# A change to a kernel

A Trainium2 kernel in raw Bass. Each change is traced through the code before it is run; then its result is given, and at the end why.

## The inputs

The reference program's inputs, by name, type and shape:

~~~text
x: float32 [16, 256, 256]
ctx_1024: float32 [16, 77, 256]
g_xattn: float32 [2]
g_ffn: float32 [2]
L0_xattn_Wq: float32 [256, 256]
L0_xattn_bq: float32 [256]
L0_xattn_Wk: float32 [256, 256]
L0_xattn_bk: float32 [256]
L0_xattn_Wv: float32 [256, 256]
L0_xattn_bv: float32 [256]
L0_xattn_Wo: float32 [256, 256]
L0_xattn_bo: float32 [256]
L0_ffn_w_gate: float32 [768, 256]
L0_ffn_w_up: float32 [768, 256]
L0_ffn_w_down: float32 [256, 768]
L1_xattn_Wq: float32 [256, 512]
L1_xattn_Wk: float32 [256, 512]
L1_xattn_Wv: float32 [256, 512]
L1_xattn_Wo: float32 [512, 256]
L1_xattn_bo: float32 [256]
L1_ffn_W_exp: float32 [256, 1024]
L1_ffn_b_exp: float32 [1024]
L1_ffn_up_weights: float32 [10, 512, 2, 2]
L1_ffn_up_bias: float32 [1024]
L1_ffn_down_weights: float32 [10, 512, 2, 2]
L1_ffn_W_con: float32 [1024, 256]
L1_ffn_b_con: float32 [256]
L1_ffn_down_bias: float32 [256]
~~~

## The kernel

This version passes the check below. Parts that the changes do not touch are left out, as marked.

~~~python
import math
from contextlib import ExitStack
import concourse.bass as bass
from concourse import mybir
# ... lines 5 to 10 stand in the diff
AX = mybir.AxisListType
P = 128
D = 256
DC = D // P
B = 16
T = 256
TT = T // P
S = 77
NT = B * TT
LN_EPS = 1e-5
BLOCK = 32
ACT_MAX = 32767.0
TINY = 1e-12
GT = 512
GTT = GT // P
HID0 = 768
HID1 = 1024
def three_passes(nc, out, w_hi, w_lo, m_hi, m_lo, start, stop):
    nc.tensor.matmul(out, w_hi, m_hi, start=start, stop=False)
    nc.tensor.matmul(out, w_hi, m_lo, start=False, stop=False)
    return nc.tensor.matmul(out, w_lo, m_hi, start=False, stop=stop)
def free_semaphores(nc, sems):
    nc.clear_and_free_semaphores(sems)
    nc.all_engine_barrier()
def quantise_weights(dve, w, code, scale, i, k, step, done):
    n = code.shape[1]
    flat = w[:, bass.ds(i * n, n)].rearrange("p (n k) -> p n k", k=BLOCK)
    cv = code[:].rearrange("p (n k) -> p n k", k=BLOCK)
    def per_block(j):
        return scale[:, j, :].unsqueeze(2).to_broadcast([P, n // BLOCK, BLOCK])
    if k > 0:
        dve.wait_ge(step, 5 * i + k)
    if k == 0:
        dve.tensor_reduce(scale[:, 0, :], flat, AX.X, ALU.max, apply_absolute_value=True).then_inc(step, 1)
    elif k == 1:
        dve.tensor_scalar(scale[:, 1, :], scale[:, 0, :], 1.0 / 7.0, TINY, ALU.mult, ALU.max).then_inc(step, 1)
    elif k == 2:
        dve.reciprocal(scale[:, 2, :], scale[:, 1, :]).then_inc(step, 1)
    elif k == 3:
        dve.tensor_tensor(cv, flat, per_block(2), ALU.mult).then_inc(step, 1)
# ... lines 51 to 54 left out
def stacked_attention(nc, env, wqkv, wo, bq, bk, bv, gbias, gate, picks, ctx_t, x_in):
# ... lines 56 to 77 left out
    with ctx:
        def sb(name, shape, dt=F32):
            return ctx.enter_context(nc.sbuf_tensor(f"a0_{name}", shape, dt))
        def sem(name):
            sems.append(nc.alloc_semaphore(f"a0_{name}"))
            return sems[-1]
# ... lines 84 to 150 left out
        def ln_normalise(act, b):
            act.wait_ge(ln_nmr, b + 1)
            for t in range(TT):
                last = act.activation(xn[:, t, :], xtile(b, t), ACT.Identity, bias=nmr[:, t:t + 1],
                                      scale=rstd[:, t:t + 1])
# ... lines 156 to 229 left out
        def load_ffn(sp):
            for n, w in enumerate(("w_gate", "w_up")):
# ... lines 232 to 235 left out
        def wait_turn(eng, moved, each, b, par):
            if isinstance(b, int):
                eng.wait_ge(moved[par], (b // 2 + 1) * each)
            else:
                eng.wait_ge(moved[par], (b - par) * (each // 2) + each)
        def move_queries(sp, what, b, par):
# ... lines 242 to 254 left out
            elif what == "qw":
# ... lines 256 to 259 left out
                for part, q in enumerate((q_hi, q_lo)):
                    sp.dma_start(q_dram[par, part], q[:, par, :, :].bitcast(F32)).then_inc(q_stored[par], 16)
# ... lines 262 to 272 left out
        def round_query(act, what, b, par):
# ... lines 274 to 276 left out
            elif what == "q1":
# ... lines 278 to 280 left out
                for c in range(C):
                    last = act.activation(q_hi[:, par, c, :], T0[:, c * T:(c + 1) * T], ACT.Identity,
# ... lines 283 to 318 left out
        with setup:
            def tmp(name, shape, dt=F32):
                return setup.enter_context(nc.sbuf_tensor(f"a0_{name}", shape, dt))
            w_raw = tmp("w_raw", [P, DC, 3 * inner])
            wo_raw = tmp("wo_raw", [P, C, D])
            c_raw = tmp("c_raw", [P, DC, B * S])
            kv_hi, kv_lo = (x[:, 0:DC * 2 * inner].rearrange("p (c n) -> p c n", c=DC) for x in flat_d)
            bo_raw = tmp("bo_raw", [P, D])
            gate_raw = tmp("gate_raw", [P, 1])
            pick_raw = tmp("pick_raw", [HEADS, HEADS, SE])
# ... lines 329 to 336 left out
            KJ = [(i, c, n0, n) for i, (n0, n) in enumerate(KN) for c in range(C)]
# ... lines 338 to 342 left out
            w_of = {part: [kv[:, :, n * inner:(n + 1) * inner] if n < 2 else w[:] for n in range(3)]
                    for part, kv, w in (("hi", kv_hi, w_hi), ("lo", kv_lo, w_lo))}
# ... lines 345 to 347 left out
            def _(sp):
                for n, cols in enumerate(W_PARTS):
                    sp.dma_start(w_raw[:, :, cols], wqkv[:, cols].rearrange("(c p) n -> p c n", p=P),
                                 ).then_inc(w_in[n], 16)
                    if n == 0:
                        for i, (n0, nn) in enumerate(KN):
                            sp.dma_start(c_raw[:, :, n0:n0 + nn],
                                         ctx_t[:, n0:n0 + nn].rearrange("(c p) n -> p c n", p=P)).then_inc(c_in[i], 16)
                        load(sp, 0, 0)
                sp.dma_start(wo_raw[:], wo.rearrange("(c p) n -> p c n", p=P)).then_inc(o_in, 16)
                sp.dma_start(bo_raw[:], gbias).then_inc(small_in, 16)
                sp.dma_start(gate_raw[:], gate).then_inc(small_in, 16)
                sp.dma_start(pick_raw[:], picks).then_inc(small_in, 16)
                sp.dma_start(bqk[:, 0, :], bq).then_inc(small_in, 16)
                sp.dma_start(bqk[:, 1, :], bk).then_inc(small_in, 16)
                sp.dma_start(bv_all[:], bv).then_inc(small_in, 16)
                load(sp, 1, 1)
                sp.wait_ge(x_loaded[0], 16)
                load(sp, 2, 0)
                sp.dma_start(raw[:], late["wqkv"][:, 2 * inner1:3 * inner1].rearrange("(c p) n -> p c n", p=P),
                             ).then_inc(raw_in, 16)
                sp.wait_ge(k_cleared, 2)
                for part, (keys, ready) in enumerate(((k_hi, k_rounded), (k_lo, k_done))):
                    sp.wait_ge(ready, len(KJ))
                    sp.dma_start(keys_dram[part].rearrange("b r c s -> r b (c s)"),
                                 keys[:].bitcast(F32).rearrange("r b c s -> r b (c s)")).then_inc(kb_stored, 16)
                for what in ("qw", "k0", "qr", "k1"):
                    move_queries(sp, what, 0, 0)
            @block.gpsimd
            def _(pool):
                pool.memset(minus_half[:], -0.5).then_inc(ln_cleared, 1)
                pool.memset(eps[:], LN_EPS).then_inc(ln_cleared, 1)
                pool.memset(zero[:], 0.0).then_inc(ln_cleared, 1)
                pool.wait_ge(ln_cleared, 3)
                for keys in (k_hi, k_lo):
                    pool.memset(keys[:, :, :, S:SE].bitcast(F32), 0.0).then_inc(k_cleared, 1)
                pool.memset(pick[:].bitcast(F32), 0.0).then_inc(cleared, 1)
                pool.memset(kb[:].bitcast(F32), 0.0).then_inc(cleared, 1)
                pool.memset(mt[:].bitcast(F32), 0.0).then_inc(cleared, 1)
                ln_inverse(pool, 0)
                pool.memset(values[:], 0.0).then_inc(v_cleared, 1)
                pool.wait_ge(v_cleared, 1)
                pool.memset(values[:, :, :, d:DV], 1.0).then_inc(v_cleared, 1)
                ln_inverse(pool, 1)
                pool.wait_ge(kb_stored, 32)
                for n in range(NST):
                    pool.memset(v_stage[n][:, :, dv1 - 1:dv1], 1.0).then_inc(ones_made, 1)
                pool.wait_ge(raw_split, 1)
                pool.memset(v_stage[NST][:, :, dv1 - 1:dv1], 1.0).then_inc(ones_made, 1)
                ln_inverse(pool, 2)
            @block.scalar
            def _(act):
                for n, cols in enumerate(W_PARTS):
                    act.wait_ge(w_in[n], 16)
                    act.activation(w_of["hi"][n], w_raw[:, :, cols], ACT.Copy).then_inc(w_rounded, 1)
                    if n == 0:
                        for i, (n0, nn) in enumerate(KN):
# ... lines 405 to 414 left out
                for n, (_, c, n0, nn) in enumerate(KJ):
                    act.wait_ge(k_sum, n + 1)
                    act.activation(k_hi[:, n0 // S:(n0 + nn) // S, c, 0:S],
                                   k_banks[n % NKB][:, 0:nn].rearrange("p (b s) -> p b s", s=S), ACT.Identity,
# ... lines 419 to 434 left out
            def _(dve):
                for n, cols in enumerate(W_PARTS):
# ... lines 437 to 441 left out
                    if n == 0:
                        for i, (n0, nn) in enumerate(KN):
# ... lines 444 to 450 left out
                for n, (_, c, n0, nn) in enumerate(KJ):
# ... lines 452 to 458 left out
                for b in range(B):
                    if b in QUERY_AT:
                        split_query(dve, "xs", QUERY_AT.index(b), QUERY_AT.index(b))
                        ln_moments(dve, QUERY_AT.index(b) + 1, (QUERY_AT.index(b) + 1) % 2)
# ... lines 463 to 467 left out
                    if b - 3 in QUERY_AT:
                        split_query(dve, "qs", QUERY_AT.index(b - 3), QUERY_AT.index(b - 3))
# ... lines 470 to 475 left out
            def _(pe):
                pe.wait_ge(w_split, 1)
                for n, (i, c, n0, nn) in enumerate(KJ):
# ... lines 479 to 488 left out
                for b in range(B):
# ... lines 490 to 494 left out
                    if b in QUERY_AT:
                        pe.wait_ge(k_done, 1)
                        make_query(pe, "xt", QUERY_AT.index(b))
                    if b - 3 in QUERY_AT:
                        make_query(pe, "q0", QUERY_AT.index(b - 3))
                        make_query(pe, "q1", QUERY_AT.index(b - 3))
# ... lines 501 to 530 left out
        FT = HID0 // P
        FW_TURNS = [([(net * FT + m % FT, m // FT * P) for m in range(4 * k, 4 * k + 4)],
                     [first_ffn.w_all[:, net, part, :, :].rearrange("p c n -> p (c n)")[:, 4 * k * P:4 * (k + 1) * P]
                      for part in range(2)])
# ... lines 535 to 574 left out
        def slots(eng, order, step, early, opening, closing):
# ... lines 576 to 616 left out
            with eng.Fori(2, (B - 6) // 2) as j:
# ... lines 618 to 629 left out
        block = ctx.enter_context(nc.Block())
        @block.sync
        def _(sp):
            def step(what, b, par):
# ... lines 634 to 649 left out
                elif what[:3] == "key":
                    n = int(what[3:])
                    c, b0, nb = KEYS1[n]
                    for part, made in enumerate((k1_rounded, k1_done)):
                        sp.wait_ge(made, n + 1)
                        sp.dma_start(late["k_dram"][:, part, c, b0 * S:(b0 + nb) * S],
                                     k_stage[n % NKS][part][:, 0:nb * S].bitcast(F32),
# ... lines 657 to 675 left out
        def _(pool):
            def step(what, b, par):
                if what == "ln":
                    ln_inverse(pool, b)
                elif what == "xn":
                    add_bias(pool, b)
                elif what == "st1":
                    pool.wait_ge(n_stats, b + 1)
                    if not (isinstance(b, int) and b == 0):
                        pool.wait_ge(n_xn, b)
                    pool.tensor_tensor(nmean2[:], zero[:], mv2[:, :, 0], ALU.subtract)
                    pool.tensor_tensor(var2[:], mv2[:, :, 1], eps[:], ALU.add).then_inc(n_eps, 1)
                    pool.wait_ge(n_eps, b + 1)
                    pool.tensor_tensor(rstd2[:], var2[:], minus_half[:], ALU.pow).then_inc(n_rstd, 1)
                    pool.wait_ge(n_rstd, b + 1)
                    pool.tensor_tensor(nmr2[:], nmean2[:], rstd2[:], ALU.mult).then_inc(n_nmr, 1)
                    pool.tensor_tensor(env["rstd_all"][:, bass.ds(b * TT, TT)], rstd2[:], zero[:], ALU.add)
                    pool.tensor_tensor(env["nmr_all"][:, bass.ds(b * TT, TT)], nmean2[:], rstd2[:],
                                       ALU.mult).then_inc(n_kept, 1)
            for b in range(3):
                add_bias(pool, b)
            slots(pool, POOL_SLOT, step, POOL_EARLY, POOL_SLOT, POOL_LAST)
        @block.scalar
        def _(act):
            def step(what, b, par):
# ... lines 701 to 722 left out
                elif what in ("s0", "s1", "s2", "s3", "s4", "s5", "s6", "s7"):
# ... lines 724 to 727 left out
                    act.activation(prob[0:S, n % 4, :, :].rearrange("p a b -> p (a b)"), (S0, S1)[n % 2][0:S, :],
                                   ACT.Exp, scale=SCALE).then_inc(probs, 1)
# ... lines 730 to 746 left out
                elif what == "st2":
# ... lines 748 to 750 left out
                    for t in range(TT):
                        last = act.activation(xn2[:, t, :], xtile(b, t), ACT.Identity, bias=nmr2[:, t:t + 1],
                                              scale=rstd2[:, t:t + 1])
# ... lines 754 to 836 left out
        def _(pe):
            def step(what, b, par):
# ... lines 839 to 860 left out
                elif what[:4] == "turn":
# ... lines 862 to 869 left out
                    for k, (tile, col) in enumerate(FW_TURNS[n][0]):
# ... lines 871 to 955 left out
def late_tensors(nc, late):
# ... lines 957 to 960 left out
    shapes += [(f"rows_{part}", [P, DC, T], F32R) for part in ("hi", "lo")]
    shapes += [(f"wq_{part}", [P, DC, inner], F32R) for part in ("hi", "lo")]
    shapes += [(f"wo_{part}", [P, C, D], F32R) for part in ("hi", "lo")]
    shapes += [("kz0", [P, C, 2, S], F32R), ("values", [P, B, heads, dv], F32),
               ("rest", [P, heads * (S + S % 2)], F32)]
    used = B * per_batch - sum(math.prod(shape[1:]) for _, shape, _ in shapes)
    shapes.insert(0, ("gap", [P, used], F32R))
    for name, shape, _ in shapes[1:]:
# ... lines 969 to 976 left out
def late_attention(nc, env, gbias):
# ... lines 978 to 999 left out
    with ctx:
        def sb(name, shape, dt=F32, side="left"):
            return ctx.enter_context(nc.sbuf_tensor(f"a1_{name}", shape, dt, side=side))
        def sem(name):
            sems.append(nc.alloc_semaphore(f"a1_{name}"))
            return sems[-1]
# ... lines 1006 to 1058 left out
        def slots(eng, order, step, prepare=(), opening=None):
# ... lines 1060 to 1082 left out
            with eng.Fori(0, (B - 4) // 2) as j:
# ... lines 1084 to 1091 left out
        block = ctx.enter_context(nc.Block())
        @block.sync
        def _(sp):
            def step(what, b, par):
# ... lines 1096 to 1106 left out
                elif what == "kb":
# ... lines 1108 to 1118 left out
                    for part in range(2):
                        if part and isinstance(b, int) and b < 2:
                            sp.wait_ge(picked, b + 1)
                        for a in range(HPC):
                            for rows in (own[a], across[a])[0:2 - part]:
                                sp.dma_start(kb[rows, par, a, part, :, :].bitcast(F32),
                                             late["k_dram"][own[a], part, :, bass.ds(b * S, S)],
# ... lines 1126 to 1176 left out
        def _(act):
            def step(what, b, par):
                if what == "xn":
# ... lines 1180 to 1184 left out
                    for t in range(TT):
                        last = act.activation(xn[:, t, :], xtile(b, t), ACT.Identity, bias=nmr[:, t:t + 1],
                                              scale=rstd[:, t:t + 1])
# ... lines 1188 to 1226 left out
                elif what in ("s0", "s1", "s2", "s3"):
# ... lines 1228 to 1231 left out
                    act.activation(prob[0:S, n % 2, :, :].rearrange("p a b -> p (a b)"),
                                   (S0, S1)[n % 2][0:S, :], ACT.Exp, scale=SCALE).then_inc(probs, 1)
# ... lines 1234 to 1530 left out
def quantised_ffn(nc, env, gate, butterfly):
# ... lines 1532 to 1534 left out
    FT = HID0 // P
    G = NT * P // GT
    sems = []
    ctx = ExitStack()
    with ctx:
        def sb(name, shape, dt=F32):
            return ctx.enter_context(nc.sbuf_tensor(f"f0_{name}", shape, dt))
        def sem(name):
            sems.append(nc.alloc_semaphore(f"f0_{name}"))
            return sems[-1]
        scales = sb("scales", [P, 5])
        codes = sb("codes", [P, 5])
# ... lines 1547 to 1550 left out
        minus = sb("minus", [P, 1])
        amax = sb("amax", [P, 2, G, FT])
        SX, SG, SU, S2, SO = range(5)
# ... lines 1554 to 1556 left out
        hid = hid_stack.enter_context(nc.sbuf_tensor("f0_hid", [P, B, FT, T], F32, side="right"))
        HT = HID1 // P
# ... lines 1559 to 1562 left out
        GW = FT * NT * P // NG
# ... lines 1564 to 1571 left out
        NCH = 24
        CW = FT * NT * P // NCH
        NR = 3
        uback = [spent[0][:, n * CW:(n + 1) * CW].bitcast(F32) for n in range(NR)]
        u_flat = env["u_dram"].rearrange("p b f t -> p (b f t)")
        u_back = [sem(f"u_back{n}") for n in range(NR)]
        u_sent = [sem(f"u_sent{n}") for n in range(4)]
        def fetch_up(sp, i):
            sp.dma_start(uback[i % NR], u_flat[:, i * CW:(i + 1) * CW]).then_inc(u_back[i % NR], 16)
# ... lines 1581 to 1585 left out
        def scale_steps(dve, k, n, done):
# ... lines 1587 to 1597 left out
            dve.tensor_tensor(codes[:, ks], small[:, 0:n], unit[:, ks], ALU.mult).then_inc(done, 1)
            dve.wait_ge(done, 5)
        def top_stage(pool, y, own, pair, net, i, multiplied, added, at):
# ... lines 1601 to 1613 left out
            last.then_inc(multiplied, 1)
            pool.wait_ge(multiplied, at + 1)
            pool.tensor_tensor(y, own, pair, ALU.add).then_inc(added, 1)
            pool.wait_ge(added, at + 1)
        with ExitStack() as ph:
            def tmp(name, shape, dt=F32):
                return ph.enter_context(nc.sbuf_tensor(f"f0_{name}", shape, dt))
            sig = tmp("sig", [P, 2, GW])
            xn = sig[:].rearrange("p a n -> p (a n)")[:, 0:GTT * D].rearrange("p (t d) -> p t d", d=D)
            scode = tmp("scode", [P, 2, GW], U16)
            xcode = scode[:].rearrange("p a n -> p (a n)")[:, 0:GTT * D].bitcast(I16).rearrange("p (t d) -> p t d", d=D)
            xt_hi = tmp("xt_hi", [P, 2, DC, GT], F32R)
            xt_lo = tmp("xt_lo", [P, 2, DC, GT], F32R)
            NU = 4
            NC = 4
            GATES = G * FT
            ACT_SIGMA = list(range(1, NG, 2))
            def before(those, i):
                return sum(n < i for n in those)
            ubuf = tmp("ubuf", [P, NU, GT])
            gmax = tmp("gmax", [P, 2, GATES // 2])
            x_step = tmp("x_step", [P, NT])
            x_start = tmp("x_start", [P, NT])
            gcode = tmp("gcode", [P, NC, GW], I16)
            top = tmp("top", [P, 1])
            top_code = tmp("top_code", [P, 1], I16)
            top_sig = tmp("top_sig", [P, 1])
            top_scode = tmp("top_scode", [P, 1], U16)
# ... lines 1642 to 1657 left out
            z_parts = gcode[:].rearrange("p n k -> p (n k)")[:, 0:4 * HT * QW].bitcast(F32).rearrange(
                "p (n t d) -> p n t d", n=2, d=QW)
            ORDER = [G - 2, G - 1] + list(range(G - 2))
# ... lines 1661 to 1669 left out
            CHUNKS_AT = [FIRST_CHUNK + i * (GATES - FIRST_CHUNK) // NG for i in range(NG)]
# ... lines 1671 to 1674 left out
            def _(dve):
# ... lines 1676 to 1680 left out
                def up_max(u):
                    dve.wait_ge(stored, GATES + u + 2)
                    dve.tensor_reduce(amax[:, 1, u // FT, u % FT:u % FT + 2], ubuf[:, u % NU:u % NU + 2, :], AX.X,
                                      ALU.max, apply_absolute_value=True).then_inc(u_maxed, 1)
                def gate(i):
                    if i in ACT_SIGMA:
                        dve.wait_ge(act_scoded, ACT_SIGMA.index(i) + 1)
                    else:
# ... lines 1689 to 1693 left out
                        dve.wait_ge(scoded, i + 1 - before(ACT_SIGMA, i))
                    dve.tensor_tensor_reduce(out=gate_part(i), in0=gcode[:, i % NC, :], in1=scode[:, i % 2, :],
                                             scale=-1.0, scalar=0.0, op0=ALU.mult, op1=ALU.max,
# ... lines 1697 to 1701 left out
                dve.tensor_scalar(x_step[:], env["rstd_all"][:], codes[:, SX:SX + 1], None, ALU.mult).then_inc(x_scaled, 1)
                dve.tensor_scalar(x_start[:], env["nmr_all"][:], codes[:, SX:SX + 1], None, ALU.mult).then_inc(x_scaled, 1)
# ... lines 1704 to 1711 left out
                for g in range(G):
                    for f in range(FT):
# ... lines 1714 to 1716 left out
                        if f % 2:
                            dve.wait_ge(stored, m + 1)
                            for side, op in enumerate((ALU.max, ALU.min)):
# ... lines 1720 to 1722 left out
                dve.wait_ge(g_maxed, GATES)
                dve.wait_ge(stored, GATES)
# ... lines 1725 to 1731 left out
                dve.tensor_scalar(top_code[:], top[:], codes[:, SG:SG + 1], None, ALU.mult).then_inc(top_coded, 1)
                for u in range(GATES):
# ... lines 1734 to 1737 left out
                for i in chunks_after(GATES - 1):
# ... lines 1739 to 1744 left out
            def _(pe):
# ... lines 1746 to 1773 left out
                for k, g in enumerate(ORDER):
                    if k >= 2:
                        pe.wait_ge(x_back[k % 2], 32 * (k // 2))
                    for f in range(FT):
                        product(1, GATES + k * FT + f, f, k % 2)
# ... lines 1779 to 1782 left out
            def _(act):
                def encode(g, tiles=GTT):
                    if g > 0:
                        act.wait_ge(x_float, g)
                    for t in range(tiles):
                        n = g * GTT + t
                        last = act.activation(xcode[:, t, :], xres[:, n, :], ACT.Identity, bias=x_start[:, n:n + 1],
                                              scale=x_step[:, n:n + 1])
# ... lines 1791 to 1802 left out
                def sigmoid(i):
                    act.wait_ge(gcoded, i + 1)
                    if i >= 2:
                        if i - 2 in ACT_SIGMA:
                            act.wait_ge(act_scoded, ACT_SIGMA.index(i - 2) + 1)
                        else:
                            act.wait_ge(scoded, i - 1 - before(ACT_SIGMA, i - 2))
                    act.activation(sig[:, i % 2, :], gcode[:, i % NC, :], ACT.Sigmoid,
                                   scale=scales[:, SG:SG + 1]).then_inc(sig_ready, 1)
                    if i in ACT_SIGMA:
# ... lines 1813 to 1815 left out
                        act.activation(scode[:, i % 2, :], sig[:, i % 2, :], ACT.Copy,
                                       scale=65536.0).then_inc(act_scoded, 1)
                for n, saved in enumerate(env["first"].k_saved):
# ... lines 1819 to 1842 left out
                for u in range(GATES):
                    m = GATES + u
                    act.wait_ge(prods, m + 1)
                    if u >= NU:
                        act.wait_ge(u_sent[u % NU], 16 * (u // NU))
                        act.wait_ge(u_maxed, (u - NU) // 2 + 1)
                    act.activation(ubuf[:, u % NU, :], mm[m % 6][:, :], ACT.Copy).then_inc(stored, 1)
                    if u == FIRST_CHUNK + 1:
                        act.wait_ge(top_coded, 1)
                        act.activation(top_sig[:], top_code[:], ACT.Sigmoid,
                                       scale=scales[:, SG:SG + 1]).then_inc(top_sigged, 1)
# ... lines 1854 to 1856 left out
            def _(pool):
                pool.dma_start(top_coef[:], bf["top_coef"]).then_inc(coef_in, 16)
                pool.dma_start(z_top, bf["w_con"].rearrange("(t p) d -> p t d", p=P)).then_inc(z_in, 16)
                pool.wait_ge(paths_in, 16)
                for s in range(1, LOW):
                    for net in range(2):
                        if s > 1:
                            pool.wait_ge(composed[net], s - 1)
                        before = path(net, s - 1)
                        if net == 0:
                            now = path(net, s).rearrange("p t (b m) -> p t b m", b=2)
                            before = before.unsqueeze(2).to_broadcast([P, HT, 2, 1 << s])
                        else:
                            now = path(net, s).rearrange("p t (m b) -> p t m b", b=2)
                            before = before.unsqueeze(3).to_broadcast([P, HT, 1 << s, 2])
                        pool.tensor_tensor(now, before, now, ALU.mult).then_inc(composed[net], 1)
                stages = [(q, i) for q in range(4) for i in range(TOP)]
                pool.wait_ge(coef_in, 16)
                pool.wait_ge(z_in, 16)
                for n, (q, i) in enumerate(stages):
                    top_stage(pool, z_top[:, :, q * QW:(q + 1) * QW], z_parts[:, 0, :, :], z_parts[:, 1, :, :], 1, i,
                              z_mul, z_add, n)
                pool.wait_ge(t_scale, 5)
                for i in range(NG):
                    if i >= NC:
                        pool.wait_ge(gated, i + 1 - NC)
                    pool.tensor_scalar(gcode[:, i % NC, :], gate_part(i), codes[:, SG:SG + 1], 1.0, ALU.mult,
                                       ALU.mult).then_inc(gcoded, 1)
            @block.sync
            def _(sp):
                sp.dma_start(tg[:], gate).then_inc(g_in, 16)
                sp.dma_start(env["first"].tg[:], late["gate"]).then_inc(g_in, 16)
                sp.dma_start(paths, bf["low_paths"]).then_inc(paths_in, 16)
                for g in range(G - 2):
                    if g == PATH_GROUP - 2:
                        for net in range(2):
                            sp.wait_ge(composed[net], LOW - 1)
                        sp.dma_start(bf["blocks_dram"], paths[:, 2 * LOWEST:2 * LOWEST + 2 * HT * P]).then_inc(
                            blocks_stored, 16)
                    sp.wait_ge(xt_split, (g + 1) * DC)
                    for part, tile in enumerate((xt_hi, xt_lo)):
                        sp.dma_start(x_dram[g, part], tile[:, g % 2, :, :].bitcast(F32)).then_inc(x_saved[g % 2], 16)
                sp.wait_ge(z_add, 4 * TOP)
                sp.dma_start(bf["w2_dram"], z_top).then_inc(z_sent, 16)
                for u in range(GATES):
                    k, f = u // FT, u % FT
                    if f == 0 and 1 <= k < G - 1:
                        sp.wait_ge(prods, GATES + k * FT)
                        if k == 1:
                            for par in range(2):
                                sp.wait_ge(x_saved[par], 16 * (G - 2))
                        g, par = ORDER[k + 1], (k + 1) % 2
                        for part, tile in enumerate((xt_hi, xt_lo)):
                            sp.dma_start(tile[:, par, :, :].bitcast(F32), x_dram[g, part]).then_inc(x_back[par], 16)
                    sp.wait_ge(stored, GATES + u + 1)
                    g = ORDER[k]
                    sp.dma_start(env["u_dram"][:, 2 * g:2 * g + 2, f, :],
                                 ubuf[:, u % NU, :].rearrange("p (b t) -> p b t", t=T)).then_inc(u_sent[u % NU], 16)
                for i in range(NR):
                    written = ORDER.index(i * CW // (2 * FT * T)) * FT + FT
                    for n in range(NU):
                        sp.wait_ge(u_sent[n], 16 * ((written + NU - 1 - n) // NU))
                    fetch_up(sp, i)
        def part(i):
            return flat[:, i * CW:(i + 1) * CW]
        y = sb("y", [P, HT, D + 1])
        z = sb("z", [P, HT, D])
        blocks = sb("blocks", [P, 2, HT, P])
        blocks_in, y_in, z_in = sem("blocks_in"), sem("y_in"), sem("z_back")
        with ExitStack() as ph:
            def tmp(name, shape, dt=F32):
                return ph.enter_context(nc.sbuf_tensor(f"f0_{name}", shape, dt))
# ... lines 1929 to 1951 stand in the diff
                for i in range(NR, NCH):
                    u_in(i)
                    if i in (8, 10):
                        net = (i - 8) // 2
                        sp.dma_start(blocks[:, net, :, :].rearrange("p t m -> p (t m)"),
                                     bf["blocks_dram"][:, net * HID1:(net + 1) * HID1]).then_inc(blocks_in, 16)
                    if i in (12, 14):
                        half = slice((i - 12) // 2 * HT // 2, ((i - 12) // 2 + 1) * HT // 2)
                        sp.dma_start(y[:, half, :], bf["w_exp_t"].rearrange("(t p) d -> p t d", p=P)[:, half, :],
                                     ).then_inc(y_in, 16)
                    if i in (16, 18):
                        half = slice((i - 16) // 2 * HT // 2, ((i - 16) // 2 + 1) * HT // 2)
                        sp.dma_start(z[:, half, :], bf["w2_dram"][:, half, :]).then_inc(z_in, 16)
            @block.tensor
            def _(pe):
                pe.wait_ge(d_max, 1)
# ... lines 1968 to 1974 stand in the diff
                                         y[:, t, 0:D], start=True, stop=True)
                    last.then_inc(unit_prod, 1)
                for t in range(HT):
                    last = pe.matmul(unit_bank[HT // 2][:, t:t + 1], blocks[:, 0, t, :], y[:, t, D:D + 1], start=True,
                                     stop=True)
# ... lines 1980 to 1995 stand in the diff
                        act.activation(y[:, 2 * n:2 * n + 2, 0:D],
                                       unit_bank[n][:, :].rearrange("p (t d) -> p t d", d=D), ACT.Copy)
                    else:
                        act.activation(y[:, :, D], unit_bank[n][:, 0:HT], ACT.Copy)
                for n in range(len(u_sent)):
                    act.wait_ge(u_sent[n], 16 * GATES // len(u_sent))
                act.activation(tg[:], tg[:], ACT.Tanh)
                act.activation(env["first"].tg[:], env["first"].tg[:], ACT.Tanh)
                act.wait_ge(d_scale, 6)
                for i in range(NCH):
                    chunk(i)
                    if i >= UNITS_FROM:
                        unit(i - UNITS_FROM)
# ... lines 2009 to 2015 stand in the diff
                dve.tensor_reduce(small[:, 5:6], cmax[:, 0:NG + 1], AX.X, ALU.max)
                dve.tensor_reduce(small[:, 4:5], amax[:, 1, :, :].rearrange("p g f -> p (g f)"), AX.X,
                                  ALU.max).then_inc(d_max, 1)
                dve.wait_ge(d_all, 1)
# ... lines 2020 to 2043 stand in the diff
            HEADS, inner = late["heads"], late["inner"]
            C, DV = inner // P, inner // HEADS + 1
            def raw_of(name):
                at = {"wq": 0, "wo": DC * inner}[name]
                return late["raw"][:, at:at + DC * inner].rearrange("p (c n) -> p c n", c=C if name == "wo" else DC)
            NO = 3
            ocode = ph.enter_context(nc.sbuf_tensor("f0_ocode", [P, NO, FT, T], I16))
            POOL_CODES, ACT_CODES = [3, 5, 7], [10, 12, 14]
            DVE_CODES = [b for b in range(B) if b not in POOL_CODES + ACT_CODES]
            o_rooms = [[x[:, n * FT * T:(n + 1) * FT * T] for x in spent] for n in range(2)]
            o_rooms.append([late["gap"][:, n * FT * T:(n + 1) * FT * T] for n in range(2)])
            NB = len(o_rooms)
            o_hi, o_lo = ([room[n].rearrange("p (f t) -> p f t", f=FT) for room in o_rooms] for n in range(2))
            back = ph.enter_context(nc.sbuf_tensor("f0_back", [P, 1], F32))
            y_pair = ph.enter_context(nc.sbuf_tensor("f0_y_pair", [P, HT, D + 1], F32))
            first = env["first"]
            xn = y_pair[:, 0:TT, 0:D]
            xt_hi, xt_lo = late["rows_hi"][:], late["rows_lo"][:]
            unit_prod, unit_out = sem("z_unit_prod"), sem("z_unit_out")
            y_mul, y_own, y_add, y_stored, z_stored = (sem(x) for x in ("y_mul", "y_own", "y_add", "y_stored", "z_stored"))
            e_max, e_all, e_scale = sem("e_max"), sem("e_all"), sem("e_scale")
            o_rounded, o_split, down, e_added = (sem(x) for x in ("o_rounded", "o_split", "down", "e_added"))
            dve_coded, pool_coded, act_coded = (sem(x) for x in ("dve_coded", "pool_coded", "act_coded"))
            def wait_coded(eng, n):
                for coded, those in ((dve_coded, DVE_CODES), (pool_coded, POOL_CODES), (act_coded, ACT_CODES)):
                    if those[0] < n:
                        eng.wait_ge(coded, sum(b < n for b in those))
            l_in, l_rounded, l_split = ({x: sem(f"{x}_{y}") for x in ("wq", "wo")} for y in ("in", "rounded", "split"))
            block = ph.enter_context(nc.Block())
            ybank = [X0, X1, S0, S1]
            z_banks = [O0, O1, T1, T0]
            @block.gpsimd
            def _(pool):
                pool.wait_ge(e_scale, 6)
                for b in POOL_CODES:
                    pool.wait_ge(o_split, b + 1 - NO)
                    pool.tensor_scalar(ocode[:, b % NO, :, :], hid[:, b, :, :], codes[:, SO:SO + 1], 1.0, ALU.mult,
                                       ALU.mult).then_inc(pool_coded, 1)
                for i in range(TOP):
                    pool.wait_ge(y_own, HT * (i + 1))
                    for k in range(2):
                        tiles = slice(k * HT // 2, (k + 1) * HT // 2)
                        pool.tensor_tensor(y[:, tiles, :], y[:, tiles, :], y_pair[:, tiles, :],
                                           ALU.add).then_inc(y_add, 1)
                    if i == 0:
                        pool.memset(first.minus_half[:], -0.5).then_inc(first.cleared, 1)
                        pool.memset(first.eps[:], LN_EPS).then_inc(first.cleared, 1)
                        pool.memset(first.zero[:], 0.0).then_inc(first.cleared, 1)
                    if i == 1:
                        wait_coded(pool, late["kz0_free"])
                        pool.memset(late["kz0"][:].bitcast(F32), 0.0).then_inc(first.kz_cleared, 1)
                pool.wait_ge(first.cleared, 3)
                pool.wait_ge(first.ln_stats, 1)
                pool.tensor_tensor(first.nmean[:], first.zero[:], first.mv[:, :, 0], ALU.subtract)
                pool.tensor_tensor(first.var[:], first.mv[:, :, 1], first.eps[:], ALU.add).then_inc(first.ln_eps, 1)
                pool.wait_ge(first.ln_eps, 1)
                pool.tensor_tensor(first.rstd[:], first.var[:], first.minus_half[:], ALU.pow).then_inc(first.ln_rstd, 1)
                pool.wait_ge(first.ln_rstd, 1)
                pool.tensor_tensor(first.nmr[:], first.nmean[:], first.rstd[:], ALU.mult).then_inc(first.ln_nmr, 1)
# ... lines 2103 to 2132 left out
            def _(dve):
                dve.tensor_reduce(small[:, 4:5], cmax[:, NG + 1:NG + 1 + NCH], AX.X, ALU.max).then_inc(e_max, 1)
# ... lines 2135 to 2138 left out
                def code(b):
                    if b not in DVE_CODES:
# ... lines 2141 to 2143 left out
                    dve.tensor_scalar(ocode[:, b % NO, :, :], hid[:, b, :, :], codes[:, SO:SO + 1], None,
# ... lines 2145 to 2190 left out
            def _(act):
                def hi(b):
                    if b in ACT_CODES:
                        act.wait_ge(o_split, b + 1 - NO)
                        act.activation(ocode[:, b % NO, :, :], hid[:, b, :, :], ACT.Identity,
                                       scale=codes[:, SO:SO + 1]).then_inc(act_coded, 1)
                        act.wait_ge(act_coded, ACT_CODES.index(b) + 1)
                    elif b in POOL_CODES:
                        act.wait_ge(pool_coded, POOL_CODES.index(b) + 1)
                    else:
                        act.wait_ge(dve_coded, DVE_CODES.index(b) + 1)
# ... lines 2202 to 2215 left out
                def top(i, n):
                    t = n % HT
                    if n < HT:
                        if n == 0 and i > 0:
                            act.wait_ge(y_add, 2 * i)
                        act.activation(y_pair[:, t, :], y[:, t ^ (1 << i), :], ACT.Identity,
                                       scale=top_coef[:, 0, i, 1, t:t + 1]).then_inc(y_mul, 1)
                    else:
                        if n == HT:
                            act.wait_ge(y_mul, HT * (i + 1))
                        act.activation(y[:, t, :], y[:, t, :], ACT.Identity,
                                       scale=top_coef[:, 0, i, 0, t:t + 1]).then_inc(y_own, 1)
                for b in range(4, B + 2):
# ... lines 2229 to 2237 left out
                    if b == 14:
                        act.wait_ge(first.ln_nmr, 1)
                        for t in range(TT):
                            last = act.activation(xn[:, t, :], xres[:, t, :], ACT.Identity,
                                                  bias=first.nmr[:, t:t + 1], scale=first.rstd[:, t:t + 1])
# ... lines 2243 to 2292 left out
class FirstFfn:
    def __init__(self, nc, stack):
        FT = HID0 // P
        self.w_all = stack.enter_context(nc.sbuf_tensor("f0_w_all", [P, 2, 2, DC, HID0], F32R))
        self.d_hi, self.d_lo = (stack.enter_context(nc.sbuf_tensor(f"f0_d_{part}", [P, FT, D], F32R))
                                for part in ("hi", "lo"))
# ... lines 2299 to 2303 left out
        def sem(name):
            self.sems.append(nc.alloc_semaphore(f"a1_{name}"))
            return self.sems[-1]
# ... lines 2307 to 2317 left out
class NextFfn:
    def __init__(self, nc, stack, h_banks, w1_dram, w2_dram, up_bias, out_bias, gate):
# ... lines 2320 to 2322 left out
        def sem(name):
            self.sems.append(nc.alloc_semaphore(f"f1_{name}"))
            return self.sems[-1]
        HT = HID1 // P
# ... lines 2327 to 2349 left out
def butterfly_ffn(nc, env, out):
    xres, banks, ident = env["xres"], env["banks"], env["ident"]
    T0, T1, X0, X1, S0, S1, O0, O1 = banks
    HT = HID1 // P
    G = NT * P // GT
    sems = []
    ctx = ExitStack()
    with ctx:
        def sb(name, shape, dt=F32):
            return ctx.enter_context(nc.sbuf_tensor(f"f1_{name}", shape, dt))
        def sem(name):
            sems.append(nc.alloc_semaphore(f"f1_{name}"))
            return sems[-1]
# ... lines 2363 to 2379 left out
        def slots(eng, step):
# ... lines 2381 to 2396 left out
            with eng.Fori(1, (G - 2) // 2) as j:
# ... lines 2398 to 2401 left out
        block = ctx.enter_context(nc.Block())
# ... lines 2403 to 2444 left out
        def _(pool):
            def rest(g):
                pool.wait_ge(ln_xn, g + 1)
                for t in range(GTT):
                    x = xres[:, bass.ds(g * GTT + t, 1), :].rearrange("p o d -> p (o d)")
                    last = pool.tensor_tensor(x, x, gb[:], ALU.add)
                last.then_inc(biased, 1)
            pool.wait_ge(gb_ready, 1)
            rest(0)
            rest(1)
            with pool.Fori(2, G) as g:
                pool.wait_ge(ln_stats, g + 1)
                pool.tensor_tensor(var[:], mv[:, :, 1], eps[:], ALU.add).then_inc(ln_eps, 1)
                pool.wait_ge(ln_eps, g + 1)
                pool.tensor_tensor(rstd[:], var[:], minus_half[:], ALU.pow).then_inc(ln_rstd, 1)
                rest(g)
        @block.scalar
        def _(act):
            def step(what, n, g, par):
                if what == "x":
                    for c in range(DC):
                        act.wait_ge(xt_ready, g * DC + c + 1)
                        act.activation(xt_hi[:, par, c, :], (T0, T1)[c][:, :], ACT.Copy).then_inc(xt_rounded, 1)
                elif what == "h":
                    act.wait_ge(h_sum, g * HT + n + 1)
                    if not (isinstance(g, int) and g == 0 and n < 2):
                        act.wait_ge(h_split, g * HT + n - 1)
                    act.activation(h[:, n % 2, :], hbank[n % 4][:, :], ACT.Gelu,
                                   bias=b1[:, n:n + 1]).then_inc(h_ready, 1)
            slots(act, step)
# ... lines 2475 to 2514 left out
        def _(sp):
            with sp.Fori(0, G) as g:
                sp.wait_ge(y_added, (g + 1) * GTT)
                sp.dma_start(out[bass.ds(g * GT, GT), :].rearrange("(t p) d -> p t d", p=P),
                             xres[:, bass.ds(g * GTT, GTT), :]).then_inc(y_sent, 16)
            sp.wait_ge(y_sent, G * 16)
# ... lines 2521 to 2536 left out
            def _(sp):
                sp.dma_start(env["ident"][:], a["ident"]).then_inc(ident_in, 16)
                sp.wait_ge(ident_in, 16)
# ... lines 2540 to 2563 left out
def kernel(**inputs):
# ... lines 2565 to 2611 left out
    chunk, beside, row, tile = np.ix_(range(2), range(2), range(16), range(4))
    stacked = ((8 * chunk + 2 * tile + beside) * 16 + row).reshape(-1)
# ... lines 2614 to 2646 left out
~~~

## The check

Each version is built for the chip and then run in the instruction-level simulator with its race detector on. The run must end, and the outputs must be finite and agree with the reference within bounds. A version can fail by a data race, a semaphore race, a deadlock, NaN or inf, wrong values, a read of memory that it has not written, or a refusal by the build. The simulator fills memory that was never written with NaN and refuses most reads of bytes that still belong to an earlier tile.

## Change 1, to the kernel above

~~~diff
--- before.py
+++ after.py
@@ -5,6 +5,7 @@
 F32 = mybir.dt.float32
 F32R = mybir.dt.float32r
 I16 = mybir.dt.int16
+I32 = mybir.dt.int32
 U16 = mybir.dt.uint16
 ALU = mybir.AluOpType
 ACT = mybir.ActivationFunctionType
@@ -1929,23 +1930,27 @@
             ucode = tmp("ucode", [P, 2, CW], I16)
             gcode = tmp("g2code", [P, 2, CW], I16)
             d_max, d_all, d_scale = sem("d_max"), sem("d_all"), sem("d_scale")
-            ucoded, u_coded, g2coded, multiplied, d_maxed = (sem(x) for x in (
-                "ucoded", "u_coded", "g2coded", "multiplied", "d_maxed"))
+            ucoded, g2coded, multiplied, d_maxed = (sem(x) for x in ("ucoded", "g2coded", "multiplied", "d_maxed"))
             unit_prod = sem("unit_prod")
             unit_bank = [X0, X1, S0, S1, O0]
             UNITS_FROM = NCH - HT // 2 - 1
-            DVE_CODES = []
-            def act_codes(i):
-                return i - sum(n < i for n in DVE_CODES)
+            POOL_CHUNKS = list(range(2, NCH, 4))
+            DVE_CHUNKS = [i for i in range(NCH) if i not in POOL_CHUNKS]
+            pool_ucode = tmp("pool_ucode", [P, CW], I32)
+            pool_gcode = tmp("pool_gcode", [P, CW], I32)
+            pool_ucoded, pool_g2coded, pool_multiplied = (sem(x) for x in (
+                "pool_ucoded", "pool_g2coded", "pool_multiplied"))
+            def wait_multiplied(eng, i):
+                eng.wait_ge(multiplied, sum(n <= i for n in DVE_CHUNKS))
             block = ph.enter_context(nc.Block())
             @block.sync
             def _(sp):
                 def u_in(i):
                     before = i - NR
-                    if before in DVE_CODES:
-                        sp.wait_ge(u_coded, DVE_CODES.index(before) + 1)
+                    if before in POOL_CHUNKS:
+                        sp.wait_ge(pool_ucoded, POOL_CHUNKS.index(before) + 1)
                     else:
-                        sp.wait_ge(ucoded, act_codes(before) + 1)
+                        sp.wait_ge(ucoded, DVE_CHUNKS.index(before) + 1)
                     fetch_up(sp, i)
                 for n in range(len(u_sent)):
                     sp.wait_ge(u_sent[n], 16 * GATES // len(u_sent))
@@ -1968,7 +1973,7 @@
                 spread_max(pe, 2, d_all)
                 pe.wait_ge(blocks_in, 32)
                 pe.wait_ge(y_in, 32)
-                pe.wait_ge(multiplied, UNITS_FROM - 1)
+                wait_multiplied(pe, UNITS_FROM - 2)
                 for n in range(HT // 2):
                     for t in range(2 * n, 2 * n + 2):
                         last = pe.matmul(unit_bank[n][:, (t - 2 * n) * D:(t - 2 * n + 1) * D], blocks[:, 0, t, :],
@@ -1980,16 +1985,21 @@
                 last.then_inc(unit_prod, 1)
             @block.scalar
             def _(act):
-                def u_code(i):
+                def chunk(i):
+                    if i in POOL_CHUNKS:
+                        k = POOL_CHUNKS.index(i)
+                        if k >= 1:
+                            act.wait_ge(pool_multiplied, k)
+                        act.activation(pool_gcode[:], part(i), ACT.Identity,
+                                       scale=minus[:, 0:1]).then_inc(pool_g2coded, 1)
+                        return
+                    j = DVE_CHUNKS.index(i)
+                    if j >= 2:
+                        act.wait_ge(multiplied, j - 1)
                     act.wait_ge(u_back[i % NR], 16 * (i // NR + 1))
-                    act.activation(ucode[:, i % 2, :], uback[i % NR], ACT.Identity,
+                    act.activation(ucode[:, j % 2, :], uback[i % NR], ACT.Identity,
                                    scale=codes[:, SU:SU + 1]).then_inc(ucoded, 1)
-                def chunk(i):
-                    if i >= 2:
-                        act.wait_ge(multiplied, i - 1)
-                    if i not in DVE_CODES:
-                        u_code(i)
-                    act.activation(gcode[:, i % 2, :], part(i), ACT.Identity, scale=minus[:, 0:1]).then_inc(g2coded, 1)
+                    act.activation(gcode[:, j % 2, :], part(i), ACT.Identity, scale=minus[:, 0:1]).then_inc(g2coded, 1)
                 def unit(n):
                     act.wait_ge(unit_prod, n + 1)
                     if n < HT // 2:
@@ -2009,7 +2019,10 @@
             @block.vector
             def _(dve):
                 def o_max(i):
-                    dve.wait_ge(multiplied, i + 1)
+                    if i in POOL_CHUNKS:
+                        dve.wait_ge(pool_multiplied, POOL_CHUNKS.index(i) + 1)
+                    else:
+                        wait_multiplied(dve, i)
                     dve.tensor_reduce(cmax[:, NG + 1 + i:NG + 2 + i], part(i), AX.X, ALU.max,
                                       apply_absolute_value=True).then_inc(d_maxed, 1)
                 dve.tensor_copy(unit[:, SU:SU + 1], scales[:, SX:SX + 1])
@@ -2020,24 +2033,30 @@
                 scale_steps(dve, SU, 2, d_scale)
                 dve.tensor_scalar(minus[:], codes[:, S2:S2 + 1], -1.0, None, ALU.mult).then_inc(d_scale, 1)
                 dve.tensor_tensor(unit[:, SO:SO + 1], scales[:, S2:S2 + 1], scales[:, SU:SU + 1], ALU.mult)
-                for i in range(NCH):
-                    if i in DVE_CODES:
-                        dve.wait_ge(u_coded, DVE_CODES.index(i) + 1)
-                    dve.wait_ge(g2coded, i + 1)
-                    dve.tensor_tensor(part(i), gcode[:, i % 2, :], ucode[:, i % 2, :],
+                for j, i in enumerate(DVE_CHUNKS):
+                    dve.wait_ge(g2coded, j + 1)
+                    dve.tensor_tensor(part(i), gcode[:, j % 2, :], ucode[:, j % 2, :],
                                       ALU.mult).then_inc(multiplied, 1)
-                    if i + 1 in DVE_CODES:
-                        if i > 0:
-                            dve.wait_ge(multiplied, i)
-                        dve.wait_ge(u_back[(i + 1) % NR], 16 * ((i + 1) // NR + 1))
-                        if i == 0:
-                            for n in range(len(u_sent)):
-                                dve.wait_ge(u_sent[n], 16 * GATES // len(u_sent))
-                        dve.tensor_scalar(ucode[:, (i + 1) % 2, :], uback[(i + 1) % NR], codes[:, SU:SU + 1], None,
-                                          ALU.mult).then_inc(u_coded, 1)
-                    if i > 0:
-                        o_max(i - 1)
-                o_max(NCH - 1)
+                    if j > 0:
+                        o_max(DVE_CHUNKS[j - 1])
+                    if i - 3 in POOL_CHUNKS:
+                        o_max(i - 3)
+                o_max(DVE_CHUNKS[-1])
+                if POOL_CHUNKS[-1] + 3 >= NCH:
+                    o_max(POOL_CHUNKS[-1])
+            @block.gpsimd
+            def _(pool):
+                pool.wait_ge(d_scale, 6)
+                for k, i in enumerate(POOL_CHUNKS):
+                    pool.wait_ge(u_back[i % NR], 16 * (i // NR + 1))
+                    if k >= 1:
+                        pool.wait_ge(pool_multiplied, k)
+                    pool.tensor_scalar(pool_ucode[:], uback[i % NR], codes[:, SU:SU + 1], 1.0, ALU.mult,
+                                       ALU.mult).then_inc(pool_ucoded, 1)
+                    pool.wait_ge(pool_ucoded, k + 1)
+                    pool.wait_ge(pool_g2coded, k + 1)
+                    pool.tensor_tensor(part(i).bitcast(I32), pool_gcode[:], pool_ucode[:],
+                                       ALU.mult).then_inc(pool_multiplied, 1)
         hid_stack.close()
         late_tensors(nc, late)
         with ExitStack() as ph:
~~~

### Trace

1. The hunks, in order.
   - A dtype name `I32` is added.
   - `u_coded`, `DVE_CODES` and `act_codes` go. `POOL_CHUNKS`, `DVE_CHUNKS`, two `[P, CW]` I32 tiles, three Pool semaphores and `wait_multiplied` arrive. `u_in` picks its release semaphore from the new lists.
   - The PE wait becomes `wait_multiplied(pe, UNITS_FROM - 2)`.
   - ACT `chunk` splits: Pool chunks fill `pool_gcode` only, and the others use slot `j % 2`.
   - `o_max` waits by owner.
   - The DVE loop runs over `DVE_CHUNKS`, and a new Pool block multiplies its chunks into `part(i).bitcast(I32)`.

2. Sizes and lists. `CW = FT * NT * P // NCH` = 6·32·128/24 = 1024. `POOL_CHUNKS` = 2, 6, 10, 14, 18, 22, which is six chunks. `DVE_CHUNKS` holds the other 18. The two new tiles add 2·1024·4 = 8 KiB per partition. The total cannot be formed, because other tiles of the phase stand in left-out lines.

3. Can the refetch of `uback` overtake its reader? `fetch_up(sp, 3)` waits `ucoded >= 1`, from chunk 0. `fetch_up(sp, 5)` has before = 2 and waits `pool_ucoded >= 1`, from Pool's read of slot 2. For i = 23, before = 20; `DVE_CHUNKS.index(20)` is 15, so `ucoded >= 16`, which is chunk 20's increment. Pool waits `u_back[2] >= 16` for chunk 2 and `u_back[0] >= 48` for chunk 6, slot 0's third load (chunks 0, 3, 6). Each slot's next load starts only after its reader's increment, so no two loads of one slot are in flight together. This closes.

4. ACT against DVE on `ucode` and `gcode`. Chunk 3 has j = 2 and waits `multiplied >= 1`, so chunk 0's multiply has finished with slot 0. Chunk 23 has j = 17 and waits `multiplied >= 16`, covering j = 15 in the same slot. DVE waits `g2coded >= j + 1`. Both ACT writes are covered as before, since `ucode` is issued first on ACT and ACT's `ucoded`/`g2coded` pair has the same shape as in the passing code. The PSUM page of the Trainium skill calls ScalarE's queue strict FIFO. No operand moved to another engine here.

5. ACT against Pool. Chunk 2 (k = 0) writes `pool_gcode` from `part(2)` and increments `pool_g2coded` to 1. Pool waits for that before overwriting `part(2)`, so the read precedes the write. Chunk 6 on ACT waits `pool_multiplied >= 1`, after which `pool_gcode` is free. Pool waits for the same value before rewriting `pool_ucode`, and waits `pool_ucoded >= k + 1` before reading it. Chunk 22 uses k = 5 throughout. The Pool-to-Pool hazard that the GPSIMD page warns of is covered by these waits.

6. Is there a cycle? DVE reaches `o_max(2)` at i = 5 and needs `pool_multiplied >= 1`. Pool needs `d_scale >= 6`, set by DVE before its loop, `u_back[2]`, and `pool_g2coded`, set by ACT before chunk 3. None of these depends on DVE passing i = 5. For chunk 18, `o_max(18)` comes at i = 21. For 22, 22 + 3 = 25 is at least 24, so the trailing `o_max(22)` runs. The maxima total 17 + 1 + 5 + 1 = 24, each chunk once. No cycle appears.

7. The PE wait. `UNITS_FROM` = 24 − 4 − 1 = 19, so `wait_multiplied(pe, 17)` asks for the count of DVE chunks up to 17, which is 14. ACT's `unit` begins at chunk 19 and needs `unit_prod`. ACT chunk 17 does not depend on PE, so 14 is reached. The matmul operands are guarded by `blocks_in` and `y_in`.

8. Legality of Pool operands: all are in SBUF, and the final multiply has I32 inputs and output. The GPSIMD page names exact integer behaviour for an all-32-bit-integer add; for a multiply the Trainium skill does not say. Either way an I32 output stores an integer bit pattern.

9. Which type do the readers of those bytes use? `hid` is allocated `[P, B, FT, T], F32`, and ACT reads `part(i)` as the gate values with a scale. The need for `.bitcast(I32)` on `part(i)` shows that the slice is not already I32. The DVE multiply writes `part(i)` uncast, so it stores the product as an fp32 value. The Pool multiply writes the integer's bits. `o_max` then reads `part(i)` without a bitcast, in `tensor_reduce(..., part(i), AX.X, ALU.max, apply_absolute_value=True)`. Is there a conversion between? For chunk 2 the only instruction between is the wait `pool_multiplied >= 1`. No line converts.

10. Numbers for that read. A product of +1000 gives 0x000003E8, an fp32 subnormal near zero. A product of −1000 gives 0xFFFFFC18: exponent field all ones, mantissa nonzero, which is a NaN. Every integer from −8388607 to −1 decodes to NaN. The products are signed gate codes times signed up codes, each within the 16-bit range, so small negative products are ordinary among 128·1024 elements per chunk. Chunk 2 therefore carries NaN into `o_max(2)`, and the maximum over `cmax[:, NG + 1:NG + 1 + NCH]` feeds the output scale.

11. Does a later reader undo it? The next phase reads `hid[:, b, :, :]` with `codes[:, SO:SO + 1]` in `tensor_scalar` and `activation`, again as F32 with no bitcast. A cast of NaN to I16 could leave finite garbage there, but the reduction has met NaN before that point. If the maximum dropped NaN, the codes would still be wrong for at least a quarter of the chunks.

12. Forecast. The synchronisation closes at every traced place. The storage type in `part(i).bitcast(I32)` does not match its F32 readers on any schedule. The first symptom expected is NaN in the reduction over chunk 2 and in the scale derived from it; finite wrong values are the alternative if NaN is swallowed by the maximum and the cast.

Verdict before the run: it produces NaN or inf (chance of passing: 6 in 100).

### Result

The version produced NaN or inf.

~~~text
NonfiniteError: f0_hid has 58145 nan elements, 44.361114501953125%
~~~

## Trying a fix

Steps 9 and 10 found it: 58145 NaNs at 44.36% make 131072 elements, one 128·1024 chunk of `f0_hid`. Pool must store fp32, from I16 codes like DVE's. Separately, Pool's new writes lack the `u_sent` waits that the removed DVE coding had; likely old `ubuf` bytes.

~~~diff
--- before.py
+++ after.py
@@ -1937,6 +1937,6 @@
             POOL_CHUNKS = list(range(2, NCH, 4))
             DVE_CHUNKS = [i for i in range(NCH) if i not in POOL_CHUNKS]
-            pool_ucode = tmp("pool_ucode", [P, CW], I32)
-            pool_gcode = tmp("pool_gcode", [P, CW], I32)
+            pool_ucode = tmp("pool_ucode", [P, CW], I16)
+            pool_gcode = tmp("pool_gcode", [P, CW], I16)
             pool_ucoded, pool_g2coded, pool_multiplied = (sem(x) for x in (
                 "pool_ucoded", "pool_g2coded", "pool_multiplied"))
@@ -2047,4 +2047,6 @@
             @block.gpsimd
             def _(pool):
+                for n in range(len(u_sent)):
+                    pool.wait_ge(u_sent[n], 16 * GATES // len(u_sent))
                 pool.wait_ge(d_scale, 6)
                 for k, i in enumerate(POOL_CHUNKS):
@@ -2056,5 +2058,5 @@
                     pool.wait_ge(pool_ucoded, k + 1)
                     pool.wait_ge(pool_g2coded, k + 1)
-                    pool.tensor_tensor(part(i).bitcast(I32), pool_gcode[:], pool_ucode[:],
+                    pool.tensor_tensor(part(i), pool_gcode[:], pool_ucode[:],
                                        ALU.mult).then_inc(pool_multiplied, 1)
         hid_stack.close()
~~~

Pool's product is then stored as fp32, from the same I16 operand form that DVE uses, so `o_max` and the next phase read its value. The two tiles shrink from 8 to 4 KiB per partition. The `u_sent` waits ask for 192, as ACT and SP already do, so they add no cycle. What remains open is whether Pool accepts I16 inputs with an F32 output, and a race hidden behind the NaN. Chance of passing: 85 in 100.

The patched version was refused by the build.

~~~text
AssertionError: tensor_tensor on nc.gpsimd: mult with in0 dt.int16, in1 dt.int16 and out dt.float32 has no Pool-engine datapath: with a floating-point out the Pool engine runs only pow, or add, subtract and mult on floating-point inputs (neuron-cc: NCC_IBIR766 "the Pool engine only supports pow/add/subtract/mult for float TensorTensor", or NCC_IXCG966 / NCC_IXCG083 when in0 is a 32- or 64-bit integer); use nc.vector.tensor_tensor
  line 2665, in kernel: build(nc, args, out)
  line 2577, in build: quantised_ffn(nc, env, a["gf0"], butterfly)
  line 2047, in quantised_ffn: @block.gpsimd
  line 2060, in _: pool.tensor_tensor(part(i), pool_gcode[:], pool_ucode[:],
~~~

### A second try, on top of the first

The first try's cause, integer bits stored where F32 is read, is untouched by this run; its patch fell short. The build stops at `pool.tensor_tensor(part(i), pool_gcode[:], pool_ucode[:],`: with a floating-point output, Pool does not multiply two integer inputs, and these are I16. The same multiply with three I32 operands built and ran in change 1. Codes must be rounded to integers before the product, so simply making the tiles F32 would lose that rounding. A repair therefore has to keep the I32 product in an I32 tile and convert its value into `part(i)`. `pool_ucode` can hold it, since SP only needs `uback` released. The conversion needs its own wait, and `pool_multiplied` must move to it, because `o_max` and ACT count it.

~~~diff
--- before.py
+++ after.py
@@ -1937,6 +1937,6 @@
             POOL_CHUNKS = list(range(2, NCH, 4))
             DVE_CHUNKS = [i for i in range(NCH) if i not in POOL_CHUNKS]
-            pool_ucode = tmp("pool_ucode", [P, CW], I16)
-            pool_gcode = tmp("pool_gcode", [P, CW], I16)
+            pool_ucode = tmp("pool_ucode", [P, CW], I32)
+            pool_gcode = tmp("pool_gcode", [P, CW], I32)
             pool_ucoded, pool_g2coded, pool_multiplied = (sem(x) for x in (
                 "pool_ucoded", "pool_g2coded", "pool_multiplied"))
@@ -1949,5 +1949,5 @@
                     before = i - NR
                     if before in POOL_CHUNKS:
-                        sp.wait_ge(pool_ucoded, POOL_CHUNKS.index(before) + 1)
+                        sp.wait_ge(pool_ucoded, 2 * POOL_CHUNKS.index(before) + 1)
                     else:
                         sp.wait_ge(ucoded, DVE_CHUNKS.index(before) + 1)
@@ -2056,8 +2056,9 @@
                     pool.tensor_scalar(pool_ucode[:], uback[i % NR], codes[:, SU:SU + 1], 1.0, ALU.mult,
                                        ALU.mult).then_inc(pool_ucoded, 1)
-                    pool.wait_ge(pool_ucoded, k + 1)
+                    pool.wait_ge(pool_ucoded, 2 * k + 1)
                     pool.wait_ge(pool_g2coded, k + 1)
-                    pool.tensor_tensor(part(i), pool_gcode[:], pool_ucode[:],
-                                       ALU.mult).then_inc(pool_multiplied, 1)
+                    pool.tensor_tensor(pool_ucode[:], pool_gcode[:], pool_ucode[:], ALU.mult).then_inc(pool_ucoded, 1)
+                    pool.wait_ge(pool_ucoded, 2 * k + 2)
+                    pool.tensor_copy(part(i), pool_ucode[:]).then_inc(pool_multiplied, 1)
         hid_stack.close()
         late_tensors(nc, late)
~~~

The all-I32 multiply built before, and the copy turns its value into fp32 for `o_max`. `pool_ucoded` now rises twice per chunk: SP waits for 2k + 1, and the uncounted product increment comes after the counted one, so it does not race. ACT refills `pool_gcode` only after the copy. Space returns to 8 KiB, which fitted. Open risks are the I32 to F32 copy on Pool and a fault behind the NaN. Chance of passing: 84 in 100.

The patched version passed the check.

The pass confirms that an I32 product converted by `pool.tensor_copy` gives `part(i)` fp32 values; the patched version was not run on a chip. It cures the fault and keeps Pool's share. The `u_sent` waits are ones that no run showed to be needed, and the lines under `if i + 1 in DVE_CODES` never ran, its list being empty. The second try's "has to" is too strong: by the build's message Pool may multiply floating-point inputs, so the rounded codes could also be converted to F32 before the multiply (not run).

## Why change 1 failed

The rule comes from the code: a tile's bytes must hold values in the dtype its readers use. Before the change every product came from DVE, written into `part(i)` as fp32, so writer and readers agreed. The build adds a second rule: with a floating-point output, Pool does not multiply two integer inputs such as these I16 codes, so here rounded codes or their integer product need a conversion of their own.

A chip would be harmed by change 1 too: it would read the same integer bits as floats, so the six Pool chunks are wrong whatever a maximum does with NaN (not run).

The trace in hindsight. Steps 9 and 10 decided it, and both hold. The result favours the first of step 12's two symptoms: NaN was refused, so the finite garbage of step 11 was not what showed. Step 8's doubt about the I32 multiply on Pool could not be settled by the first message; the patched version keeps that multiply and agrees with the reference within bounds. Step 2's space total rested on left-out lines; change 1 and the patched version, with the two tiles at 8 KiB together, were both built. The 16-bit range of the up codes in step 10 rests partly on left-out lines.

To carry over. When a change writes a tile through a `.bitcast` view of another dtype, check every later reader's dtype and, where the same bits mean another value there, find the line that converts; synchronisation that closes says nothing about the bits.
